# A change to a kernel

A Trainium2 kernel in raw Bass. Each change is traced through the code before it is run; then its result is given, and at the end why.

## The inputs

The reference program's inputs, by name, type and shape:

~~~text
dense_ctx: float32 [512, 16]
ids: int32 [512, 39]
tbl_0: float32 [1000, 64]
tbl_1: float32 [12500, 64]
tbl_2: float32 [125000, 64]
tbl_3: float32 [12500, 64]
tbl_4: float32 [1000, 64]
tbl_5: float32 [12500, 64]
tbl_6: float32 [125000, 64]
tbl_7: float32 [1250, 64]
tbl_8: float32 [125000, 64]
tbl_9: float32 [1250, 64]
tbl_10: float32 [12500, 64]
tbl_11: float32 [1250, 64]
tbl_12: float32 [1250, 64]
tbl_13: float32 [1000, 64]
tbl_14: float32 [12500, 64]
tbl_15: float32 [1250, 64]
tbl_16: float32 [1000, 64]
tbl_17: float32 [1250, 64]
tbl_18: float32 [12500, 64]
tbl_19: float32 [1000, 64]
tbl_20: float32 [1000, 64]
tbl_21: float32 [1250, 64]
tbl_22: float32 [1250, 64]
tbl_23: float32 [1250, 64]
tbl_24: float32 [1250, 64]
tbl_25: float32 [12500, 64]
tbl_26: float32 [1250, 64]
tbl_27: float32 [1250, 64]
tbl_28: float32 [1250, 64]
tbl_29: float32 [1250, 64]
tbl_30: float32 [1250, 64]
tbl_31: float32 [1250, 64]
tbl_32: float32 [1250, 64]
tbl_33: float32 [1250, 64]
tbl_34: float32 [1000, 64]
tbl_35: float32 [1000, 64]
tbl_36: float32 [1000, 64]
tbl_37: float32 [1000, 64]
tbl_38: float32 [1250, 64]
W_top1: float32 [757, 512]
b_top1: float32 [512]
W_top2: float32 [512, 256]
b_top2: float32 [256]
W_top3: float32 [256, 1]
~~~

## The kernel

This version passes the check below. Lines that stand in the diff are not repeated here, as marked.

~~~python
from contextlib import ExitStack
import numpy as np
import concourse.bass as bass
from concourse import mybir
P = 128
B = 512
D = 64
FIELDS = 39
DENSE = 16
PARTS = 3
SMALL_ROWS = 1280
CMAX = SMALL_ROWS // P
N1, N2 = 512, 256
NB1, NB2 = N1 // P, N2 // P
# ... lines 15 to 25 stand in the diff
    big = [f for f in range(FIELDS) if rows[f] > SMALL_ROWS]
    cols = [-(-rows[f] // P) for f in small]
    groups = []
    at = 0
    while at < len(small):
        n = 1
        while n < GROUP and at + n < len(small) and cols[at + n] == cols[at]:
            n += 1
        groups.append((at, n, cols[at]))
        at += n
    ns, nb = len(small), len(big)
    known = []
    for i in range(ns):
        g = next(g for g, (f0, n, _) in enumerate(groups) if i < f0 + n)
        known.append(next(s for s, last in enumerate(SNAP_AFTER) if g <= last))
    ss = [(("s", i), ("s", j)) for j in range(ns) for i in range(j)]
    sb = [(("s", i), ("b", j)) for i in range(ns) for j in range(nb)]
    bb = [(("b", i), ("b", j)) for j in range(nb) for i in range(j)]
    half = len(SNAP_AFTER) // 2
    def stage(pair):
        return max(known[x[1]] for x in pair if x[0] == "s")
    pairs = [p for p in ss if stage(p) < half] + bb + [p for p in sb if stage(p) < half]
    for s in range(half, len(SNAP_AFTER)):
        pairs += [p for p in ss + sb if stage(p) == s]
    sizes = [sum(1 for p in ss if stage(p) == 0), P, P, P, P]
    sizes.append(len(pairs) - sum(sizes))
    assert max(sizes[:-1]) <= P and sizes[-1] + DENSE <= P
    chunks, at = [], 0
    for n in sizes:
        chunks.append(pairs[at:at + n])
        at += n
    needs = [max(stage(p) for p in chunk if p[0][0] == "s") for chunk in chunks]
    return small, big, cols, groups, chunks, needs
def selectors(chunks, ns, nb):
    use = []
    for c, chunk in enumerate(chunks):
        for side in (0, 1):
            for kind in "sb":
                if any(pair[side][0] == kind for pair in chunk):
                    use.append((c, side, kind))
    return use
def build(nc, rows, idx_big, ids_small, tables, big_tables, dense, w1, w2, vectors, ident_c, group_c, add_c,
          select_c, out):
    f32, bf16, i32 = mybir.dt.float32, mybir.dt.bfloat16, mybir.dt.int32
    ALU = mybir.AluOpType
    ACT = mybir.ActivationFunctionType
    AX = mybir.AxisListType
    small, big, cols, groups, chunks, needs = plan(rows)
    NS, NBIG, NG, NCH = len(small), len(big), len(groups), len(chunks)
    KS, KB = PARTS * NS, PARTS * NBIG
    col0 = [sum(cols[:f]) for f in range(NS + 1)]
# ... lines 77 to 82 stand in the diff
    with ExitStack() as ctx:
        def sb(name, shape, dt):
            return ctx.enter_context(nc.sbuf_tensor(name, shape, dt))
        def sem(name):
            return ctx.enter_context(nc.semaphore(name))
        table = sb("table", [P, col0[NS] * D], f32)
# ... lines 89 to 99 stand in the diff
        col_mask = sb("col_mask", [P, NG, B], bf16)
        masked = sb("masked", [P, 2, B], bf16)
        stack_s = sb("stack_s", [KS, len(SNAP_AFTER), B], bf16)
        idx = sb("idx", [P, TILES * NBIG], i32)
        rows_b = sb("rows_b", [P, TILES, NBIG, D], f32)
        sum_b = sb("sum_b", [P, TILES, NBIG], f32)
        rest_b = sb("rest_b", [P, TILES, NBIG], f32)
# ... lines 107 to 113 stand in the diff
        vec = sb("vec", [P, V_W3 + NB2], f32)
        ident = sb("ident", [P, P], bf16)
        group_rows = sb("group_rows", [NS, NG * P], bf16)
        add_cols = sb("add_cols", [P, NG * KS], bf16)
        select = sb("select", [KS, len(uses) * P], bf16)
        ident_f = sb("ident_f", [P, P], f32)
        h1 = sb("h1", [P, NB1, B], f32)
        h2 = sb("h2", [P, NB2, B], f32)
        y = sb("y", [1, B], f32)
        bank = [ctx.enter_context(nc.psum_tensor(f"bank{i}", [P, 2, B], f32)) for i in range(2)]
        low = [bank[0][:, 0, :], bank[0][:, 1, :], bank[1][:, 0, :], bank[1][:, 1, :]]
# ... lines 125 to 144 stand in the diff
        w1_in = [sem(f"w1_in{c}") for c in range(NCH)]
        ident_made = sem("ident_made")
        table_in = [sem(f"table_in{g}") for g in range(NG)]
        gathered = [sem(f"gathered{t}") for t in range(TILES)]
        out_written = sem("out_written")
        parts_zeroed = sem("parts_zeroed")
        ids_cut, ids_cut_b = sem("ids_cut"), sem("ids_cut_b")
        row_spread, row_copied = sem("row_spread"), sem("row_copied")
        col_spread, col_copied = sem("col_spread"), sem("col_copied")
        onehot_made, mask_made = sem("onehot_made"), sem("mask_made")
        rows_summed, high_made, rest_made, mid_made, parts_made = (
            sem("rows_summed"), sem("high_made"), sem("rest_made"), sem("mid_made"), sem("parts_made"))
        folded = sem("folded")
        picked, masked_made, stacked, snapped = sem("picked"), sem("masked_made"), sem("stacked"), sem("snapped")
        big_summed, big_high, big_rest, big_mid, big_parts = (
# ... lines 160 to 183 stand in the diff
            for g in range(1, NG):
                load_table(g)
                if g == 2:
                    sp.dma_start(select[:, :], select_c).then_inc(select_in, 16)
                if g == 3:
                    load_w1(0)
                if g == 5:
                    load_w1(1)
            for c in range(2, NCH):
# ... lines 193 to 199 stand in the diff
        def _(pool):
            pool.wait_ge(idx_in, 16)
            for t in range(TILES):
                for f in range(NBIG):
                    k = t * NBIG + f
                    nc.gpsimd.indirect_dma_start(
                        rows_b[:, t, f, :], None, big_tables[f],
                        bass.IndirectOffsetOnAxis(ap=idx[:, k:k + 1], axis=0)).then_inc(gathered[t], 16)
        @block.scalar
# ... lines 209 to 223 stand in the diff
                q = n * QUAD
                nc.scalar.copy(col_all[0:q, g % 2, :], SEL_B[0:q, :]).then_inc(col_copied, 1)
# ... lines 226 to 287 stand in the diff
            dve.wait_ge(ids_in, 16)
            nc.vector.tensor_single_scalar(row_i[:, :], ids_s[:, :], P - 1, ALU.bitwise_and).then_inc(ids_cut, 1)
            nc.vector.tensor_single_scalar(col_i[:, :], ids_s[:, :], 7, ALU.logical_shift_right).then_inc(ids_cut, 1)
            dve.wait_ge(ids_cut, 1)
            nc.vector.tensor_copy(row_b[:, :], row_i[:, :]).then_inc(ids_cut_b, 1)
# ... lines 293 to 304 stand in the diff
            def sum_rows(g):
                f0, n, c = groups[g]
                a, b = col0[f0], col0[f0 + n]
                if g in FOLD:
# ... lines 309 to 332 stand in the diff
                dve.wait_ge(picked, g + 1)
                if g >= 2:
# ... lines 335 to 347 stand in the diff
                dve.wait_ge(big_rest, r + 1)
                nc.vector.tensor_copy(parts_b[:, a:b, 1, :], rest_b[:, a:b, :]).then_inc(big_mid, 1)
# ... lines 350 to 413 stand in the diff
                                         start=q == 0, stop=q == D // FOLDED - 1)
                i.then_inc(folded, 1)
            def pick(g):
                f0, n, _ = groups[g]
                pe.wait_ge(onehot_made, g + 1)
                pe.wait_ge(parts_made, g + 1)
                if g >= 1:
                    pe.wait_ge(masked_made, g)
                for j in range(n):
                    i = nc.tensor.matmul(PICK[j * QUAD:(j + 1) * QUAD, :], parts[:, f0 + j, :], onehot[:, f0 + j, :],
                                         start=True, stop=True)
                i.then_inc(picked, 1)
            def stack(g):
                q = groups[g][1] * QUAD
                if g == 0:
                    pe.wait_ge(add_in, 16)
                pe.wait_ge(masked_made, g + 1)
                done = sum(1 for last in SNAP_AFTER if last < g)
                if done:
# ... lines 433 to 530 stand in the diff
    from concourse.bass_utils import run_bass_kernel_spmd
    x = {k: np.asarray(v) for k, v in inputs.items()}
    tbl = [x[f"tbl_{f}"] for f in range(FIELDS)]
    rows = [t.shape[0] for t in tbl]
    small, big, cols, groups, chunks, _ = plan(rows)
    NS, NBIG = len(small), len(big)
    KS, KB = PARTS * NS, PARTS * NBIG
    padded = []
    for f, c in zip(small, cols):
        t = np.concatenate([tbl[f], np.zeros((c * P - rows[f], D), tbl[f].dtype)])
# ... lines 541 to 547 stand in the diff
    field.update({("b", i): f for i, f in enumerate(big)})
    W = x["W_top1"]
    w1 = np.zeros((P, len(chunks), N1), W.dtype)
    for c, chunk in enumerate(chunks):
        at = [upper[tuple(sorted((field[a], field[b])))] for a, b in chunk]
        w1[:len(at), c] = W[at]
    w1[len(chunks[-1]):len(chunks[-1]) + DENSE, -1] = W[W.shape[0] - DENSE:]
    w2 = np.ascontiguousarray(x["W_top2"].reshape(NB1, P, N2).transpose(1, 0, 2))
    slot = np.arange(P) % QUAD
    column = np.where(slot < PARTS * CMAX, slot % CMAX, -1)
    vectors = np.concatenate([
        np.arange(P, dtype=np.float32)[:, None], column.astype(np.float32)[:, None],
        x["b_top1"].reshape(NB1, P).T, x["b_top2"].reshape(NB2, P).T, x["W_top3"].reshape(NB2, P).T], axis=1)
    ident = np.eye(P, dtype=ml_dtypes.bfloat16)
    group_rows = np.zeros((NS, len(groups) * P), ml_dtypes.bfloat16)
    for g, (f0, n, _) in enumerate(groups):
        for j in range(n):
            group_rows[f0 + j, g * P + j * QUAD:g * P + (j + 1) * QUAD] = 1
    uses = selectors(chunks, NS, NBIG)
    add_cols = np.zeros((P, len(groups) * KS), ml_dtypes.bfloat16)
    for g, (f0, n, _) in enumerate(groups):
        for j in range(n):
            for q in range(PARTS * CMAX):
                add_cols[j * QUAD + q, g * KS + q // CMAX * NS + f0 + j] = 1
    select = np.zeros((KS, len(uses) * P), ml_dtypes.bfloat16)
    for u, (c, side, kind) in enumerate(uses):
        for m, pair in enumerate(chunks[c]):
            if pair[side][0] == kind:
                for k in range(PARTS):
                    select[k * (NS if kind == "s" else NBIG) + pair[side][1], u * P + m] = 1
    nc = bacc.Bacc("TRN2", target_bir_lowering=False, num_devices=1)
    arrays = {
        "idx_big": idx_big, "ids_small": ids_small, "small_tables": tables,
        "dense": np.ascontiguousarray(x["dense_ctx"].T), "w1": w1, "w2": w2, "vectors": vectors,
        "ident": ident, "group_rows": group_rows, "add_cols": add_cols, "select": select,
    }
    for f in big:
        arrays[f"big_table_{f}"] = tbl[f]
    ap = {n: nc.dram_tensor("in_" + n, a.shape, mybir.dt.from_np(a.dtype), kind="ExternalInput").ap() for n, a in arrays.items()}
    out = nc.dram_tensor("y_out", (B, 1), mybir.dt.float32, kind="ExternalOutput").ap()
    build(nc, rows, ap["idx_big"], ap["ids_small"], ap["small_tables"], [ap[f"big_table_{f}"] for f in big],
          ap["dense"], ap["w1"], ap["w2"], ap["vectors"], ap["ident"], ap["group_rows"], ap["add_cols"], ap["select"], out)
    r = run_bass_kernel_spmd(nc, [{"in_" + n: a for n, a in arrays.items()}], core_ids=[0])
    return r.results[0]["y_out"]
~~~

## The check

Each version is built for the chip and then run in the instruction-level simulator with its race detector on. The run must end, and the outputs must be finite and agree with the reference within bounds. A version can fail by a data race, a semaphore race, a deadlock, NaN or inf, wrong values, a read of memory that it has not written, or a refusal by the build. The simulator fills memory that was never written with NaN and refuses most reads of bytes that still belong to an earlier tile. The race detector takes semaphore waits and drains, with what follows from them, as order. Queue order serves between TensorE's matmuls and transposes, except in the row-tile case below; on another engine it does not order a compute instruction's write after an earlier compute instruction's read, whatever the distance. It also counts as data races, when nothing orders them, two engines on one PSUM bank and 32-partition quadrant, reads included; two matmuls from different row tiles of one tiling mode into one bank and quadrant; and two Pool instructions in which different Q7 cores both read or both write the same 16 partitions, the cores being counted from each operand's start partition. A wait on an engine's compute instruction covers its earlier compute instructions. Most reads of SBUF or PSUM bytes last written under another tensor's name are refused, padding included.

## Change 1, to the kernel above

~~~diff
--- before.py
+++ after.py
@@ -15,11 +15,11 @@
 TILES = B // P
 GROUP = 4
 QUAD = 32
+HALF = B // 2
 assert PARTS * CMAX <= QUAD
-A0, A1 = 0, 384
-B0, B1 = 384, 512
+RANGES = [(0, 256), (256, 384), (384, 512)]
 SNAP_AFTER = [3, 5, 6, 7]
-FOLD = ()
+FOLD = (1, 3)
 FOLDED = 8
 def plan(rows):
     small = sorted((f for f in range(FIELDS) if rows[f] <= SMALL_ROWS), key=lambda f: (-rows[f], f))
@@ -77,6 +77,9 @@
     uses = selectors(chunks, NS, NBIG)
     early = [c for c in range(NCH) if all(b[0] == "s" for _, b in chunks[c])]
     late = [c for c in range(NCH) if c not in early]
+    picks = [(c, 0, B) for c in early] + [(c, a, b) for a, b in RANGES for c in late]
+    E, L = len(early), len(late)
+    assert max(b - a for a, b in RANGES) <= HALF and max(FOLD, default=0) <= SNAP_AFTER[0]
     assert len(early) == 2 and len(late) == 4 and len(SNAP_AFTER) == 4 and SNAP_AFTER[-1] == NG - 1
     NP5 = len(chunks[-1])
     V_P, V_C, V_B1, V_B2, V_W3 = 0, 1, 2, 2 + NB1, 2 + NB1 + NB2
@@ -89,11 +92,11 @@
         row_sum = sb("row_sum", [P, col0[NS]], f32)
         rest = sb("rest", [P, 2, GROUP * CMAX], f32)
         parts = sb("parts", [P, NS, QUAD], bf16)
-        ids_s = sb("ids_s", [NS, B], i32)
-        row_i = sb("row_i", [NS, B], i32)
-        col_i = sb("col_i", [NS, B], i32)
-        row_b = sb("row_b", [NS, B], bf16)
-        col_b = sb("col_b", [NS, B], bf16)
+        ids_s = sb("ids_s", [P, B], i32)
+        row_i = sb("row_i", [P, B], i32)
+        col_i = sb("col_i", [P, B], i32)
+        row_b = sb("row_b", [P, B], bf16)
+        col_b = sb("col_b", [P, B], bf16)
         row_all = sb("row_all", [P, 2, GROUP, B], bf16)
         col_all = sb("col_all", [P, 2, B], bf16)
         onehot = sb("onehot", [P, NS, B], bf16)
@@ -107,7 +110,6 @@
         parts_b = sb("parts_b", [P, TILES, PARTS, NBIG], bf16)
         stack_b = sb("stack_b", [KB, B], bf16)
         factor = sb("factor", [P, 2, B], f32)
-        factor_b = sb("factor_b", [P, 2, 2, P], f32)
         z = sb("z", [P, NCH, B], f32)
         w1_s = sb("w1_s", [P, NCH, N1], f32)
         w2_s = sb("w2_s", [P, NB1, N2], f32)
@@ -125,20 +127,13 @@
         high = [ctx.enter_context(nc.psum_tensor(f"bank{i}", [P, B], f32)) for i in range(4, 8)]
         PICK, STACK = high[0], high[2]
         SEL_A, SEL_B = high[1], high[3]
+        SEL = (SEL_A, SEL_B)
         sel_b = [x[:, :].rearrange("p (s c n) -> p s c n", s=2, c=2) for x in (SEL_A, SEL_B)]
         def adder(g):
             return add_cols[:, g * KS:(g + 1) * KS]
         def selector(c, side, kind, m):
             u = uses.index((c, side, kind))
             return select[0:KS if kind == "s" else KB, u * P:u * P + m]
-        def both_factors(to, c, cols_to, m, a, b, s):
-            for side in (0, 1):
-                mine = [kind for kind in "sb" if (c, side, kind) in uses]
-                for kind in mine:
-                    src = stack_s[:, s, a:b] if kind == "s" else stack_b[:, a:b]
-                    i = nc.tensor.matmul(to[side][0:m, cols_to[side]], selector(c, side, kind, m), src,
-                                         start=kind == mine[0], stop=kind == mine[-1])
-            return i
         ids_in, idx_in, ident_in, vec_in, group_in = (
             sem("ids_in"), sem("idx_in"), sem("ident_in"), sem("vec_in"), sem("group_in"))
         add_in, select_in, dense_in, w2_in = sem("add_in"), sem("select_in"), sem("dense_in"), sem("w2_in")
@@ -160,24 +155,25 @@
             sem("big_summed"), sem("big_high"), sem("big_rest"), sem("big_mid"), sem("big_parts"))
         big_turned, big_stacked = sem("big_turned"), sem("big_stacked")
         selected, factor_copied, z_made = sem("selected"), sem("factor_copied"), sem("z_made")
-        selected_b, factor_copied_b, z_made_b = sem("selected_b"), sem("factor_copied_b"), sem("z_made_b")
         l1_done, h1_made, l2_done, h2_made, l3_done, y_made = (
             sem("l1_done"), sem("h1_made"), sem("l2_done"), sem("h2_made"), sem("l3_done"), sem("y_made"))
-        halves = [0]
-        for _, n, _ in groups:
-            halves.append(halves[-1] + -(-n // 2))
         block = ctx.enter_context(nc.Block())
+        def factors(k):
+            c, a, b = picks[k]
+            if b - a > HALF:
+                return SEL_A[:, 0:b - a], SEL_B[:, 0:b - a]
+            return SEL[k % 2][:, 0:b - a], SEL[k % 2][:, HALF:HALF + b - a]
         @block.sync
         def _(sp):
             def load_table(g):
-                f0, n, _ = groups[g]
+                f0, n, c = groups[g]
                 for f in range(f0, f0 + n):
-                    a, b = col0[f] * D, col0[f + 1] * D
-                    sp.dma_start(table[:, a:b], tables[:, a:b]).then_inc(table_in[g], 16)
+                    for h in range(2):
+                        a, b = (col0[f] + h * c // 2) * D, (col0[f] + (h + 1) * c // 2) * D
+                        sp.dma_start(table[:, a:b], tables[:, a:b]).then_inc(table_in[g], 16)
             def load_w1(c):
                 sp.dma_start(w1_s[:, c, :], w1[:, c, :]).then_inc(w1_in[c], 16)
             sp.dma_start(ids_s[:, :], ids_small).then_inc(ids_in, 16)
-            sp.dma_start(group_rows[:, :], group_c).then_inc(group_in, 16)
             sp.dma_start(vec[:, :], vectors).then_inc(vec_in, 16)
             load_table(0)
             sp.dma_start(add_cols[:, :], add_c).then_inc(add_in, 16)
@@ -193,7 +189,7 @@
                 load_w1(c)
             sp.dma_start(z[NP5:NP5 + DENSE, NCH - 1, :], dense).then_inc(dense_in, 16)
             sp.dma_start(w2_s[:, :, :], w2).then_inc(w2_in, 16)
-            sp.wait_ge(y_made, 2)
+            sp.wait_ge(y_made, len(RANGES))
             sp.dma_start(out.rearrange("b one -> one b"), y[:, :]).then_inc(out_written, 16)
             sp.wait_ge(out_written, 16)
         @block.gpsimd
@@ -209,15 +205,17 @@
         def _(act):
             act.dma_start(idx[:, :], idx_big).then_inc(idx_in, 16)
             act.dma_start(ident[:, :], ident_c).then_inc(ident_in, 16)
+            act.dma_start(group_rows[:, :], group_c).then_inc(group_in, 16)
             def copy_spread(g):
                 _, n, _ = groups[g]
                 if g >= 2:
                     act.wait_ge(onehot_made, g - 1)
+                act.wait_ge(row_spread, g + 1)
                 for h in range(2):
                     m = min(2, n - 2 * h)
                     if m > 0:
-                        act.wait_ge(row_spread, halves[g] + h + 1)
-                        nc.scalar.copy(row_all[:, g % 2, 2 * h:2 * h + m, :], bank[h][:, 0:m, :]).then_inc(row_copied, 1)
+                        i = nc.scalar.copy(row_all[:, g % 2, 2 * h:2 * h + m, :], bank[h][:, 0:m, :])
+                i.then_inc(row_copied, 1)
                 act.wait_ge(col_spread, g + 1)
                 if g >= 2:
                     act.wait_ge(mask_made, g - 1)
@@ -226,62 +224,79 @@
             def snap(s):
                 act.wait_ge(stacked, SNAP_AFTER[s] + 1)
                 nc.scalar.copy(stack_s[:, s, :], STACK[0:KS, :]).then_inc(snapped, 1)
-            def copy_factor(c, a, b):
+            def copy_factor(k):
+                c, a, b = picks[k]
                 m = len(chunks[c])
-                act.wait_ge(selected, c + 1)
-                if c >= 2:
-                    act.wait_ge(z_made, c - 1)
-                nc.scalar.copy(factor[0:m, c % 2, a:b], SEL_A[0:m, a:b]).then_inc(factor_copied, 1)
+                act.wait_ge(selected, k + 1)
+                if k >= 2:
+                    act.wait_ge(z_made, k - 1)
+                nc.scalar.copy(factor[0:m, k % 2, 0:b - a], factors(k)[0][0:m]).then_inc(factor_copied, 1)
             def sum_big(t):
                 act.wait_ge(gathered[t], 16 * NBIG)
                 for f in range(NBIG):
                     i = nc.scalar.activation(rows_b[:, t, f, :], rows_b[:, t, f, :], ACT.Copy,
                                              accum_out=sum_b[:, t, f:f + 1])
                 i.then_inc(big_summed, 1)
-            def copy_turned(r, a, b):
+            def copy_turned(r):
+                a, b = RANGES[r]
                 act.wait_ge(big_turned, r + 1)
-                nc.scalar.copy(stack_b[:, a:b], SEL_B[0:KB, a:b]).then_inc(big_stacked, 1)
-            def relu1(r, a, b):
+                nc.scalar.copy(stack_b[:, a:b], factors(E + r * L)[0][0:KB]).then_inc(big_stacked, 1)
+            def relu1(r):
+                a, b = RANGES[r]
                 for n in range(NB1):
                     act.wait_ge(l1_done, r * NB1 + n + 1)
                     nc.scalar.activation(h1[:, n, a:b], low[n][:, a:b], ACT.Relu,
                                          bias=vec[:, V_B1 + n:V_B1 + n + 1]).then_inc(h1_made, 1)
-            def relu2(r, a, b):
+            def relu2(r):
+                a, b = RANGES[r]
                 for m in range(NB2):
                     act.wait_ge(l2_done, r * NB2 + m + 1)
                     nc.scalar.activation(h2[:, m, a:b], (PICK, STACK)[m][:, a:b], ACT.Relu,
                                          bias=vec[:, V_B2 + m:V_B2 + m + 1]).then_inc(h2_made, 1)
+            def copy_y(r):
+                a, b = RANGES[r]
+                act.wait_ge(l3_done, r + 1)
+                nc.scalar.copy(y[:, a:b], PICK[0:1, a:b]).then_inc(y_made, 1)
+            copy_spread(0)
             act.wait_ge(ident_in, 16)
             nc.scalar.copy(ident_f[:, :], ident[:, :]).then_inc(ident_made, 1)
-            for g in range(NG):
+            for g in range(1, NG):
                 copy_spread(g)
-                if g == 4:
+                if g == 6:
                     sum_big(0)
+            act.wait_ge(vec_in, 16)
             snap(0)
-            copy_factor(0, 0, B)
+            copy_factor(0)
             sum_big(1)
+            copy_turned(0)
             snap(1)
-            copy_factor(1, 0, B)
-            act.wait_ge(vec_in, 16)
+            copy_factor(1)
+            copy_factor(2)
             snap(2)
+            copy_factor(3)
+            snap(3)
+            copy_factor(4)
+            copy_factor(5)
             sum_big(2)
-            copy_turned(0, A0, A1)
-            copy_factor(late[0], A0, A1)
-            snap(3)
-            for c in late[1:]:
-                copy_factor(c, A0, A1)
-            relu1(0, A0, A1)
-            copy_turned(1, B0, B1)
-            for h in range(2):
-                act.wait_ge(selected_b, h + 1)
-                nc.scalar.copy(factor_b[:, h, :, :], sel_b[h][:, 0, :, :]).then_inc(factor_copied_b, 1)
-            relu2(0, A0, A1)
-            act.wait_ge(l3_done, 1)
-            nc.scalar.copy(y[:, A0:A1], PICK[0:1, A0:A1]).then_inc(y_made, 1)
-            relu1(1, B0, B1)
-            relu2(1, B0, B1)
-            act.wait_ge(l3_done, 2)
-            nc.scalar.copy(y[:, B0:B1], SEL_A[0:1, B0:B1]).then_inc(y_made, 1)
+            copy_turned(1)
+            relu1(0)
+            copy_factor(6)
+            copy_factor(7)
+            relu2(0)
+            copy_factor(8)
+            copy_factor(9)
+            copy_y(0)
+            copy_turned(2)
+            relu1(1)
+            copy_factor(10)
+            copy_factor(11)
+            relu2(1)
+            copy_factor(12)
+            copy_factor(13)
+            copy_y(1)
+            relu1(2)
+            relu2(2)
+            copy_y(2)
         @block.vector
         def _(dve):
             nc.vector.memset(parts[:, :, :], 0.0).then_inc(parts_zeroed, 1)
@@ -293,12 +308,13 @@
             dve.wait_ge(ids_cut, 2)
             nc.vector.tensor_copy(col_b[:, :], col_i[:, :]).then_inc(ids_cut_b, 1)
             dve.wait_ge(vec_in, 16)
-            def make_masks(g):
+            def make_onehot(g):
                 f0, n, _ = groups[g]
-                q = n * QUAD
-                dve.wait_ge(row_copied, halves[g + 1])
+                dve.wait_ge(row_copied, g + 1)
                 nc.vector.tensor_scalar(onehot[:, f0:f0 + n, :], row_all[:, g % 2, 0:n, :], vec[:, V_P:V_P + 1],
                                         None, ALU.is_equal).then_inc(onehot_made, 1)
+            def make_mask(g):
+                q = groups[g][1] * QUAD
                 dve.wait_ge(col_copied, g + 1)
                 nc.vector.tensor_scalar(col_mask[0:q, g, :], col_all[0:q, g % 2, :], vec[0:q, V_C:V_C + 1],
                                         None, ALU.is_equal).then_inc(mask_made, 1)
@@ -309,24 +325,28 @@
                     dve.wait_ge(folded, FOLD.index(g) + 1)
                     src = SEL_A[:, 0:(b - a) * FOLDED].rearrange("p (r e) -> p r e", e=FOLDED)
                 else:
-                    dve.wait_ge(table_in[g], 16 * n)
+                    dve.wait_ge(table_in[g], 32 * n)
                     src = table[:, a * D:b * D].rearrange("p (r d) -> p r d", d=D)
                 nc.vector.tensor_reduce(row_sum[:, a:b], src, AX.X, ALU.add).then_inc(rows_summed, 1)
-            def split_sums(g):
+            def split_sums(g, step):
                 f0, n, c = groups[g]
                 s = row_sum[:, col0[f0]:col0[f0 + n]].rearrange("p (f c) -> p f c", c=c)
                 part = [parts[:, f0:f0 + n, k * CMAX:k * CMAX + c] for k in range(PARTS)]
                 r = rest[:, g % 2, 0:n * c].rearrange("p (f c) -> p f c", c=c)
-                dve.wait_ge(rows_summed, g + 1)
-                if g == 0:
-                    dve.wait_ge(parts_zeroed, 1)
-                nc.vector.tensor_copy(part[0], s).then_inc(high_made, 1)
-                dve.wait_ge(high_made, g + 1)
-                nc.vector.tensor_tensor(r, s, part[0], ALU.subtract).then_inc(rest_made, 1)
-                dve.wait_ge(rest_made, g + 1)
-                nc.vector.tensor_copy(part[1], r).then_inc(mid_made, 1)
-                dve.wait_ge(mid_made, g + 1)
-                nc.vector.tensor_tensor(part[2], r, part[1], ALU.subtract).then_inc(parts_made, 1)
+                if step == 0:
+                    dve.wait_ge(rows_summed, g + 1)
+                    if g == 0:
+                        dve.wait_ge(parts_zeroed, 1)
+                    nc.vector.tensor_copy(part[0], s).then_inc(high_made, 1)
+                elif step == 1:
+                    dve.wait_ge(high_made, g + 1)
+                    nc.vector.tensor_tensor(r, s, part[0], ALU.subtract).then_inc(rest_made, 1)
+                elif step == 2:
+                    dve.wait_ge(rest_made, g + 1)
+                    nc.vector.tensor_copy(part[1], r).then_inc(mid_made, 1)
+                else:
+                    dve.wait_ge(mid_made, g + 1)
+                    nc.vector.tensor_tensor(part[2], r, part[1], ALU.subtract).then_inc(parts_made, 1)
             def mask_picked(g):
                 q = groups[g][1] * QUAD
                 dve.wait_ge(mask_made, g + 1)
@@ -335,13 +355,19 @@
                     dve.wait_ge(stacked, g - 1)
                 nc.vector.tensor_tensor(masked[0:q, g % 2, :], PICK[0:q, :], col_mask[0:q, g, :],
                                         ALU.mult).then_inc(masked_made, 1)
-            def multiply(c, a, b):
+            def multiply(k):
+                c, a, b = picks[k]
                 m = len(chunks[c])
-                dve.wait_ge(factor_copied, c + 1)
-                nc.vector.tensor_tensor(z[0:m, c, a:b], factor[0:m, c % 2, a:b], SEL_B[0:m, a:b],
+                dve.wait_ge(factor_copied, k + 1)
+                nc.vector.tensor_tensor(z[0:m, c, a:b], factor[0:m, k % 2, 0:b - a], factors(k)[1][0:m],
                                         ALU.mult).then_inc(z_made, 1)
-            def split_big(r, a, b):
+            def sum_big(t):
+                dve.wait_ge(gathered[t], 16 * NBIG)
+                nc.vector.tensor_reduce(sum_b[:, t, :], rows_b[:, t, :, :], AX.X, ALU.add).then_inc(big_summed, 1)
+            def split_big(r):
+                a, b = (x // P for x in RANGES[r])
                 s = sum_b[:, a:b, :]
+                dve.wait_ge(big_summed, b)
                 nc.vector.tensor_copy(parts_b[:, a:b, 0, :], s).then_inc(big_high, 1)
                 dve.wait_ge(big_high, r + 1)
                 nc.vector.tensor_tensor(rest_b[:, a:b, :], s, parts_b[:, a:b, 0, :], ALU.subtract).then_inc(big_rest, 1)
@@ -350,64 +376,64 @@
                 dve.wait_ge(big_mid, r + 1)
                 nc.vector.tensor_tensor(parts_b[:, a:b, 2, :], rest_b[:, a:b, :], parts_b[:, a:b, 1, :],
                                         ALU.subtract).then_inc(big_parts, 1)
-            make_masks(0)
-            make_masks(1)
+            make_onehot(0)
+            make_mask(0)
             for g in range(NG):
                 sum_rows(g)
-                split_sums(g)
-                for c in early:
-                    if g == SNAP_AFTER[needs[c]] + 1:
-                        multiply(c, 0, B)
-                if g + 2 < NG:
-                    make_masks(g + 2)
-                mask_picked(g)
-            dve.wait_ge(big_summed, A1 // P)
-            split_big(0, A0 // P, A1 // P)
-            for c in late:
-                multiply(c, A0, A1)
-            t = TILES - 1
-            dve.wait_ge(gathered[t], 16 * NBIG)
-            nc.vector.tensor_reduce(sum_b[:, t, :], rows_b[:, t, :, :], AX.X, ALU.add).then_inc(big_summed, 1)
-            dve.wait_ge(big_summed, TILES)
-            split_big(1, t, t + 1)
-            for h in range(2):
-                dve.wait_ge(factor_copied_b, h + 1)
-                for i in range(2):
-                    c = late[2 * h + i]
-                    m = len(chunks[c])
-                    nc.vector.tensor_tensor(z[0:m, c, B0:B1], factor_b[0:m, h, i, :], sel_b[h][0:m, 1, i, :],
-                                            ALU.mult).then_inc(z_made_b, 1)
+                if g == 5:
+                    multiply(0)
+                if g == 6:
+                    split_big(0)
+                split_sums(g, 0)
+                if g >= 1:
+                    mask_picked(g - 1)
+                elif g == 0:
+                    make_onehot(1)
+                split_sums(g, 1)
+                if g >= 1 and g + 1 < NG:
+                    make_onehot(g + 1)
+                split_sums(g, 2)
+                if g + 1 < NG:
+                    make_mask(g + 1)
+                split_sums(g, 3)
+            multiply(1)
+            mask_picked(NG - 1)
+            for k in range(2, 6):
+                multiply(k)
+            split_big(1)
+            for k in range(6, 10):
+                multiply(k)
+            sum_big(TILES - 1)
+            split_big(2)
+            for k in range(10, 14):
+                multiply(k)
         @block.tensor
         def _(pe):
             def spread(g):
                 f0, n, _ = groups[g]
-                for h in range(2):
-                    if n > 2 * h:
-                        if g >= 1:
-                            pe.wait_ge(row_copied, halves[g - 1] + h + 1)
-                        for j in range(2 * h, min(2 * h + 2, n)):
-                            i = nc.tensor.matmul(bank[h][:, j - 2 * h, :],
-                                                 ident[0:NS, f0 + j:f0 + j + 1].broadcast_to([NS, P]),
-                                                 row_b[:, :], start=True, stop=True)
-                        i.then_inc(row_spread, 1)
+                if g >= 1:
+                    pe.wait_ge(row_copied, g)
+                for j in range(n):
+                    q = slice(j * QUAD, (j + 1) * QUAD)
+                    k = j * QUAD + f0 + j
+                    i = nc.tensor.matmul(low[j], ident[q, k:k + 1].broadcast_to([QUAD, P]), row_b[q, :],
+                                         start=True, stop=True)
+                i.then_inc(row_spread, 1)
                 if g == 0:
                     pe.wait_ge(group_in, 16)
                 if g >= 1:
                     pe.wait_ge(col_copied, g)
                 i = nc.tensor.matmul(SEL_B[0:n * QUAD, :], group_rows[:, g * P:g * P + n * QUAD],
-                                     col_b[:, :], start=True, stop=True)
+                                     col_b[0:NS, :], start=True, stop=True)
                 i.then_inc(col_spread, 1)
             def fold(g):
                 f0, n, _ = groups[g]
                 a, b = col0[f0], col0[f0 + n]
-                pe.wait_ge(table_in[g], 16 * n)
+                pe.wait_ge(table_in[g], 32 * n)
                 if g == FOLD[0]:
                     pe.wait_ge(ident_made, 1)
                 else:
                     pe.wait_ge(rows_summed, FOLD[FOLD.index(g) - 1] + 1)
-                used = sum(1 for c in early if SNAP_AFTER[needs[c]] < g)
-                if used:
-                    pe.wait_ge(factor_copied, used)
                 src = table[:, a * D:b * D].rearrange("p (r q e) -> p r q e", q=D // FOLDED, e=FOLDED)
                 for q in range(D // FOLDED):
                     i = nc.tensor.matmul(SEL_A[:, 0:(b - a) * FOLDED], ident_f[:, :], src[:, :, q, :],
@@ -433,98 +459,140 @@
                     pe.wait_ge(snapped, done)
                 nc.tensor.matmul(STACK[0:KS, :], adder(g)[0:q, :], masked[0:q, g % 2, :],
                                  start=g == 0, stop=g == NG - 1, skip_group_check=True).then_inc(stacked, 1)
-            def select_pairs(c, a, b):
-                pe.wait_ge(snapped, needs[c] + 1)
-                if c == 0:
+            def free_banks(k):
+                if k == 0:
+                    pe.wait_ge(col_copied, NG)
+                    if FOLD:
+                        pe.wait_ge(rows_summed, FOLD[-1] + 1)
+                elif k <= E:
+                    pe.wait_ge(z_made, k)
+                else:
+                    pe.wait_ge(z_made, k - 1)
+            def select_pairs(k):
+                c, a, b = picks[k]
+                m, s = len(chunks[c]), needs[c]
+                pe.wait_ge(snapped, s + 1)
+                if k == 0:
                     pe.wait_ge(select_in, 16)
-                    pe.wait_ge(col_copied, NG)
-                else:
-                    pe.wait_ge(z_made, c)
-                folds = sum(1 for g in FOLD if g <= SNAP_AFTER[needs[c]])
-                if folds:
-                    pe.wait_ge(rows_summed, FOLD[folds - 1] + 1)
-                both_factors((SEL_A, SEL_B), c, (slice(a, b),) * 2, len(chunks[c]), a, b, needs[c]).then_inc(selected, 1)
-            def turn_big(r, a, b):
+                if k >= E:
+                    pe.wait_ge(big_stacked, (k - E) // L + 1)
+                free_banks(k)
+                for side, to in enumerate(factors(k)):
+                    mine = [kind for kind in "sb" if (c, side, kind) in uses]
+                    for kind in mine:
+                        src = stack_s[:, s, a:b] if kind == "s" else stack_b[:, a:b]
+                        i = nc.tensor.matmul(to[0:m], selector(c, side, kind, m), src,
+                                             start=kind == mine[0], stop=kind == mine[-1])
+                i.then_inc(selected, 1)
+            def turn_big(r):
+                a, b = RANGES[r]
                 pe.wait_ge(big_parts, r + 1)
+                free_banks(E + r * L)
+                to = factors(E + r * L)[0]
                 for t in range(a // P, b // P):
-                    i = nc.tensor.matmul(SEL_B[0:KB, t * P:(t + 1) * P], parts_b[:, t, :, :], ident[:, :],
+                    i = nc.tensor.matmul(to[0:KB, t * P - a:(t + 1) * P - a], parts_b[:, t, :, :], ident[:, :],
                                          start=True, stop=True)
                 i.then_inc(big_turned, 1)
-            def layer1(c, a, b, count=None):
+            def layer1(k):
+                c, a, b = picks[k]
+                if k == 0:
+                    pe.wait_ge(row_copied, NG)
                 if c == NCH - 1:
                     pe.wait_ge(dense_in, 16)
                 pe.wait_ge(w1_in[c], 16)
-                k = len(chunks[c]) + (DENSE if c == NCH - 1 else 0)
+                pe.wait_ge(z_made, k + 1)
+                rows_c = len(chunks[c]) + (DENSE if c == NCH - 1 else 0)
                 for n in range(NB1):
-                    if count is not None and c == late[0]:
-                        pe.wait_ge(h1_made, count + n + 1)
-                    w = nc.tensor.matmul(low[n][:, a:b], w1_s[0:k, c, n * P:(n + 1) * P], z[0:k, c, a:b],
+                    if k > E and (k - E) % L == 0:
+                        pe.wait_ge(h1_made, ((k - E) // L - 1) * NB1 + n + 1)
+                    w = nc.tensor.matmul(low[n][:, a:b], w1_s[0:rows_c, c, n * P:(n + 1) * P], z[0:rows_c, c, a:b],
                                          start=c == 0, stop=c == NCH - 1, skip_group_check=True)
                     if c == NCH - 1:
                         w.then_inc(l1_done, 1)
-            def early_layer1(c):
-                pe.wait_ge(z_made, c + 1)
-                if c == 0:
-                    pe.wait_ge(row_copied, halves[NG])
-                layer1(c, 0, B)
-            def layer2(r, a, b):
+            def layer2(r):
+                a, b = RANGES[r]
                 if r == 0:
                     pe.wait_ge(w2_in, 16)
+                else:
+                    pe.wait_ge(y_made, r)
                 for m in range(NB2):
                     for n in range(NB1):
                         pe.wait_ge(h1_made, r * NB1 + n + 1)
                         w = nc.tensor.matmul((PICK, STACK)[m][:, a:b], w2_s[:, n, m * P:(m + 1) * P], h1[:, n, a:b],
                                              start=n == 0, stop=n == NB1 - 1)
                     w.then_inc(l2_done, 1)
-            def layer3(r, to, a, b):
+            def layer3(r):
+                a, b = RANGES[r]
                 for m in range(NB2):
-                    pe.wait_ge(h2_made, r * NB2 + m + 1)
-                    w = nc.tensor.matmul(to[0:1, a:b], vec[:, V_W3 + m:V_W3 + m + 1], h2[:, m, a:b],
+                    pe.wait_ge(h2_made, (r + 1) * NB2)
+                    w = nc.tensor.matmul(PICK[0:1, a:b], vec[:, V_W3 + m:V_W3 + m + 1], h2[:, m, a:b],
                                          start=m == 0, stop=m == NB2 - 1)
                 w.then_inc(l3_done, 1)
             pe.wait_ge(ident_in, 16)
             pe.wait_ge(ids_cut_b, 2)
-            ahead = 3
-            for g in range(ahead):
-                spread(g)
-            for g in range(NG):
-                if g in FOLD:
-                    fold(g)
-                pick(g)
-                for x in (ahead + 2 * g, ahead + 2 * g + 1):
-                    if x < NG:
-                        spread(x)
-                for c in early:
-                    if g == SNAP_AFTER[needs[c]] + 1:
-                        early_layer1(c)
-                stack(g)
-                for c in early:
-                    if g == SNAP_AFTER[needs[c]]:
-                        select_pairs(c, 0, B)
-            turn_big(0, A0, A1)
-            pe.wait_ge(big_stacked, 1)
-            select_pairs(late[0], A0, A1)
-            for i, c in enumerate(late):
-                if i + 1 < len(late):
-                    select_pairs(late[i + 1], A0, A1)
-                pe.wait_ge(z_made, c + 1)
-                layer1(c, A0, A1)
-            layer2(0, A0, A1)
-            turn_big(1, B0, B1)
-            pe.wait_ge(big_stacked, 2)
-            for h in range(2):
-                for i in range(2):
-                    c = late[2 * h + i]
-                    w = both_factors((sel_b[h][:, 0, i, :], sel_b[h][:, 1, i, :]), c, (slice(0, P),) * 2, P, B0, B1,
-                                     len(SNAP_AFTER) - 1)
-                w.then_inc(selected_b, 1)
-            layer3(0, PICK, A0, A1)
-            for i, c in enumerate(late):
-                pe.wait_ge(z_made_b, i + 1)
-                layer1(c, B0, B1, 0)
-            pe.wait_ge(y_made, 1)
-            layer2(1, B0, B1)
-            layer3(1, SEL_A, B0, B1)
+            spread(0)
+            spread(1)
+            spread(2)
+            fold(1)
+            pick(0)
+            spread(3)
+            stack(0)
+            pick(1)
+            spread(4)
+            fold(3)
+            stack(1)
+            pick(2)
+            spread(5)
+            stack(2)
+            pick(3)
+            spread(6)
+            spread(7)
+            stack(3)
+            pick(4)
+            select_pairs(0)
+            stack(4)
+            pick(5)
+            layer1(0)
+            turn_big(0)
+            stack(5)
+            pick(6)
+            select_pairs(1)
+            layer1(1)
+            stack(6)
+            pick(7)
+            select_pairs(2)
+            select_pairs(3)
+            stack(7)
+            layer1(2)
+            layer1(3)
+            select_pairs(4)
+            select_pairs(5)
+            layer1(4)
+            turn_big(1)
+            layer1(5)
+            select_pairs(6)
+            select_pairs(7)
+            layer2(0)
+            layer1(6)
+            select_pairs(8)
+            layer1(7)
+            select_pairs(9)
+            layer3(0)
+            layer1(8)
+            turn_big(2)
+            layer1(9)
+            select_pairs(10)
+            select_pairs(11)
+            layer2(1)
+            layer1(10)
+            select_pairs(12)
+            layer1(11)
+            select_pairs(13)
+            layer3(1)
+            layer1(12)
+            layer1(13)
+            layer2(2)
+            layer3(2)
 def kernel(**inputs):
     import ml_dtypes
     import concourse.bacc as bacc
@@ -541,7 +609,9 @@
         padded.append(t.reshape(c, P, D).transpose(1, 0, 2).reshape(P, c * D))
     tables = np.concatenate(padded, axis=1)
     ids = x["ids"]
-    ids_small = np.ascontiguousarray(ids[:, small].T)
+    ids_small = np.zeros((P // QUAD, QUAD, B), ids.dtype)
+    ids_small[:, :NS] = ids[:, small].T
+    ids_small = ids_small.reshape(P, B)
     idx_big = np.ascontiguousarray(ids[:, big].reshape(TILES, P, NBIG).transpose(1, 0, 2).reshape(P, TILES * NBIG))
     upper = {pair: k for k, pair in enumerate(zip(*np.triu_indices(FIELDS, k=1)))}
     field = {("s", i): f for i, f in enumerate(small)}
~~~

### Trace

1. Hunks in order.
   - Constants: HALF=256, three RANGES, FOLD=(1,3).
   - `picks`, E, L: with the asserts E=2 and L=4, 14 picks (2 early, then 3×4 late).
   - ids_s, row_i, col_i, row_b, col_b go from NS to 128 partitions; `factor_b` goes; `SEL` comes.
   - The `_b` semaphores and `halves` go; `factors(k)` comes (one SEL bank per late pick).
   - SP: each table load is split in two (32*n per group); group_rows moves to the ACT queue; final wait is y_made ≥ 3.
   - ACT: one row_copied per group; copy_factor, copy_turned, relu and copy_y by pick or range; new order.
   - DVE: onehot, mask and split steps are interleaved; multiply(k), split_big(r); new order.
   - PE: spread on 32-row tiles, `free_banks`, and a handwritten schedule.
   - Host: ids_small is replicated in four 32-row blocks.

2. Are the sizes consistent? The pairs number 39·38/2 = 741. `sizes` is s0, 4×128, last, with last+16 ≤ 128, so s0 ≥ 117. s0 is a number of pairs within groups 0..3, at most 16 fields, so s0=120 and last=109. Six chunks result, and the assert fixes E=2 and L=4. Eight groups of at most 4 give NS ≤ 32, so `ids_small[:, :NS]` fits QUAD.

3. Is the new spread legal and correct? Member j uses partitions j*32..j*32+31 and column k = j*32+f0+j. Since f0+j < 32, the single 1 lies inside the block and picks row f0+j of the replica. Start partitions 0/32/64/96 are legal row tiles. Outputs are low[0..3], four separate 2 KiB banks, so different row tiles never meet in one bank. The next spread waits `row_copied, g`. The increment on the last matmul covers the earlier ones, since the Trainium skill's TensorE page states that matmuls complete in program order. Values and banks hold.

4. Table halves: two DMAs per field give 32 per field, and both `sum_rows` and `fold` wait 32*n, the full count. With c=1 the first half would be empty; the small tables have 1000 or 1250 rows, so c is 8 or 10. For c ≥ 2 the halves tile the range.

5. Fold: (b-a)*8 ≤ 4·10·8 = 320 columns of SEL_A. fold(1) waits ident_made, given after copy_spread(0). fold(3) waits rows_summed ≥ 2. Pick 0 waits rows_summed ≥ 4 and col_copied ≥ 8 before using SEL_A and SEL_B. The banks are ordered.

6. First trips of the loops. PE issues spread 0, 1, 2, fold(1), pick(0). spread(2) needs row_copied 2, from copy_spread(1), which has no onehot wait. pick(0) needs onehot 1, from make_onehot(0) before the loop, and parts 1, from DVE g=0. In that trip make_onehot(1) needs row_copied 2, available. DVE g=1 waits folded 1, issued, then picked 1, issued. This proceeds.

7. Middle trip g=3: `sum_rows(3)` needs folded 2. fold(3) sits after spread(4), which needs row_copied 4. copy_spread(3) needs onehot_made 2 and mask_made 2, both from trip 0. mask_picked(2) needs picked 3 and stacked 1. pick(3) then gets onehot 4, parts 4 and masked 3. spread(6) and spread(7) follow; copy_spread(7) needs onehot 6 and mask 6, made in DVE trip g=4, which needs only picked 4. No cycle here.

8. Same-engine reuse: `rest[:, g%2]` is rewritten by step 1 of g after a wait on high_made g+1, a later DVE instruction than the read of g-2. That closes the write-after-read. `masked` is guarded by stacked g-1, row_all by onehot_made g-1, and col_all by mask_made g-1.

9. Trip g=5: PE runs pick(4), select_pairs(0). snapped 1 comes from snap(0), after copy_spread(7), with stacked 4 from stack(3). ACT copy_factor(0) follows, and DVE `if g == 5: multiply(0)` gives z_made = 1. PE then does stack(4), pick(5), layer1(0) with `pe.wait_ge(z_made, k + 1)` = 1. All are satisfiable.

10. Next on PE is turn_big(0). Its first wait is `pe.wait_ge(big_parts, r + 1)` = 1. DVE g=6 runs split_big(0), needing big_summed 2 from ACT sum_big(0) and sum_big(1), both placed before copy_turned(0). To enter trip 6, trip 5 needs picked 5 and stacked 3, which exist. So this wait passes.

11. Then `free_banks(E + r * L)` = free_banks(2). Which branch? k=2 is not 0; `elif k <= E:` has 2 ≤ 2, true, so it issues `pe.wait_ge(z_made, k)` = 2. Who raises z_made? Only `multiply`: multiply(0) in trip 5 gave 1, and the second is `multiply(1)` after DVE's group loop.

12. Can multiply(1) happen? It waits `factor_copied, k + 1` = 2, from copy_factor(1), which waits selected 2, from select_pairs(1). PE's list is `turn_big(0)`, `stack(5)`, `pick(6)`, `select_pairs(1)`, so that instruction lies behind the blocked wait on the same queue.

13. Is there any other route? ACT order is sum_big(1), copy_turned(0), snap(1), copy_factor(1). copy_turned(0) waits big_turned 1, which turn_big(0) itself would give. DVE finishes trip 6, since mask_picked(5) needs only picked 6 and stacked 4, both before turn_big. In trip 7 mask_picked(6) waits picked 7 from pick(6), also behind turn_big. All three queues stop: PE at z_made ≥ 2, ACT at big_turned ≥ 1, DVE at picked ≥ 7. z_made stays at 1 on every schedule.

14. The remaining pick order: chunk 2 ends at pair 376 and C(33,2)=528 pairs are known by stage 1, so copy_factor(2) before snap(2) holds. Chunk 3 ends at 504 and C(37,2)=666 are known by stage 2, so select_pairs(3) before stack(7) holds. Late h1 waits use range r-1, and layer2(r) waits y_made r; these look consistent but are never reached.

15. SBUF: factor_b frees 2 KiB per partition, and the widened id tiles keep their bytes per partition. PSUM is unchanged. No new operand is illegal in the printed lines. An empty DMA for one-column tables would be an earlier fault, but the printed heights of the small tables, 1000 and 1250, give none. The certain fault is the cycle in steps 11 to 13: the forecast is that the run stops with TensorE waiting for z_made 2 before the pair selection that would lead to it.

Verdict before the run: it deadlocks (chance of passing: 3 in 100).

### Result

The version deadlocked.

~~~text
DeadlockException: Deadlock detected!
simulate(): machine quiescent with 12 timeline(s) still parked — deadlock:
  Core 0: PE waits for DVE, DVE waits for PE.
  Core 0: PE is stuck at I-787 (Matmult, kernel.py:493): z_made (Sem157) is 1 and must be >= 2. DVE I-597 (TensorTensor, kernel.py:362) would add 1, but comes 5 instructions after I-588, where DVE is stuck; 12 more instructions would add to it.
  Core 0: DVE is stuck at I-588 (EventSemaphore, just before kernel.py:356): picked (Sem144) is 6 and must be >= 7. PE I-798 (Matmult, kernel.py:449) would add 1, but comes 8 instructions after I-787, where PE is stuck; 1 more instruction would add to it.
  Core 0: ACT is stuck at I-334 (TensorCopy, kernel.py:243): big_turned (Sem153) is 0 and must be >= 1. PE I-788 (Matmult, kernel.py:493) would add 1, but comes 1 instruction after I-787, where PE is stuck; 2 more instructions would add to it.
  Core 0: SP is stuck at I-123 (DMACopy, kernel.py:193): y_made (Sem163) is 0 and must be >= 3. ACT I-393 (TensorCopy
~~~

## Trying a fix

Steps 11 to 13 found it: I-787 is turn_big(0), held at z_made 1 of 2 by `free_banks`; I-588 (picked 6 of 7) and I-334 (big_turned 0) wait behind it. Only pick 0 must be finished there, so the turn needs z_made `E + r * L - 1`. The SP line is cut.

~~~diff
--- before.py
+++ after.py
@@ -488,5 +488,5 @@
                 a, b = RANGES[r]
                 pe.wait_ge(big_parts, r + 1)
-                free_banks(E + r * L)
+                pe.wait_ge(z_made, E + r * L - 1)
                 to = factors(E + r * L)[0]
                 for t in range(a // P, b // P):
~~~

The turn waits for z_made 1, 5 and 9: picks 0, 4 and 8 have left its bank, and the last two counts are unchanged. The new risk is select_pairs(1) overwriting SEL_A before copy_turned(0) reads it; its wait for snapped 2 covers that copy, since snap(1) follows it on ACT. The remaining PE, ACT and DVE orders recount without a cycle. A race in the part never yet reached is the remaining doubt. Chance of passing: 89 in 100.

The patched version passed the check.

The passing run confirms that the cycle is gone and shows no second fault; the patched version was not run on a chip. The patch cures the fault: turn 0 still waits for pick 0, the last full-width user of SEL_A issued before it, and turns 1 and 2 keep counts 5 and 9. Nothing of the change is given up. The overwrite of SEL_A by select_pairs(1) rests on `snapped` 2, an indirect wait that a reordering of ACT could lose.

## Why change 1 failed

The deciding rule comes from the code: a queue cannot pass a wait whose increment depends on its own later instructions. The original kernel issued `turn_big(0, A0, A1)` after the group loop, behind `early_layer1(1)`, which had already waited for `z_made` 2. The Trainium skill's page on debugging hangs lists unsatisfiable semaphore waits as a cause, so a chip would hang too (not run).

The trace in hindsight. Steps 11 to 13 decided it. Step 7 is false in saying that trip g=4 "needs only picked 4": it also waits for `stacked` 2, `row_copied` 6 and `col_copied` 6, among others. Step 13 is false in saying that `mask_picked(5)` "needs only picked 6 and stacked 4": it also waits for `mask_made` 6. All of these can be met, so the cycle stands. Step 14's C(33,2) and C(37,2) count 23 and 27 small fields known and 10 big ones, which follows from the printed table heights. The empty DMA of steps 4 and 15 stopped neither run; the printed heights give no one-column table. The trace named no second fault, and the patched version, which ran to the end, showed none.

To carry over. When the instructions of a queue are reordered or a wait is added, follow each wait to its increment through every engine and check that no link stands behind the wait in the same queue.
